# A change to a kernel

A Trainium2 kernel in raw Bass. Each change is traced through the code before it is run; then its result is given, and at the end why.

## The kernel

This version passes the check below. Parts that the changes do not touch are left out, as marked.

~~~python
import numpy as np
import concourse.bass as bass
import concourse.mybir as mybir
F32 = mybir.dt.float32
F32R = mybir.dt.float32r
U32 = mybir.dt.uint32
ALU = mybir.AluOpType
ACT = mybir.ActivationFunctionType
AX = mybir.AxisListType
P = 128
BATCH, SEQ, D = 2, 1024, 256
KEYS, DC = 64, 192
# ... lines 13 to 18 left out
NBLK = BATCH * SEQ // T
BPB = SEQ // T
KC = D // P
PAIRS = HEADS // 2
PW = 2 * HD
GPC = P // PW
MXW = 2 * HEADS
CK = DC // 2
# ... lines 27 to 31 left out
SCALE = float(HD) ** -0.5
DPAIRS = PAIRS // 2
# ... lines 34 to 38 left out
WIDTHS = {"wq": KC * D, "ga": KC * GA, "w1": KC * F1, "w2": NF1 * D, "lb": DFF, "wi": KC * DFF, "wo": NFF * D}
CHUNKS = {"wq": KC, "ga": KC, "w1": KC, "w2": NF1, "lb": 1, "wi": KC, "wo": NFF}
HIGH_ORDER = ["wq", "w1", "w2", "wi", "ga", "lb", "wo"]
# ... lines 42 to 49 left out
def build(nc, io):
    sb = lambda name, shape, dt=F32: nc.alloc_sbuf_tensor(name, [shape[0], int(np.prod(shape[1:]))], dt)
    sems = {}
    def sem(name):
        if name not in sems:
            sems[name] = nc.alloc_semaphore(name)
        return sems[name]
    def r3(t, a, lo=0, hi=None, rows=P):
        v = t[0:rows, lo:hi] if hi is not None else t[0:rows, lo:]
        return v.rearrange("p (a n) -> p a n", a=a)
    def pair(name, a, width):
        return tuple(r3(sb(f"{name}_{hl}", [P, width], F32R), a) for hl in "hl")
    def here():
        return -(-nc.sbuf_base // 32) * 32
    def over(name, shape, dt, offset):
        return nc.alloc_sbuf_tensor_at(name, [shape[0], int(np.prod(shape[1:]))], dt, offset=offset)
    room = here()
    hid_h = sb("hid_h", [P, NFF * T], F32R)
    hid_l_at = here()
    hid_l = sb("hid_l", [P, NFF * T], F32R)
    r1 = over("r1", [P, NFF * T], F32, hid_l_at)
    HH, HL, R1 = r3(hid_h, NFF), r3(hid_l, NFF), r3(r1, NFF)
    XTC = pair("xtc", KC, KC * T)
    AT = pair("at", 2, 2 * T)
    ET = pair("et", 1, P)
    ET_END = pair("et_end", 1, P)
    x2, x3, x4 = (sb(n, [P, NT * D]) for n in ("x2", "x3", "x4"))
    X2, X3, X4 = (r3(t, NT) for t in (x2, x3, x4))
    room_end = nc.sbuf_base
    XTF = pair("xtf", KC, KC * T)
    am = sb("am", [P, 3 * T])
    xn2 = sb("xn2", [P, NT * D])
    wh, wl, raw = {}, {}, {}
    for n, width in WIDTHS.items():
        wh[n] = sb(n + "_h", [P, width], F32R)
        at = here()
        wl[n] = sb(n + "_l", [P, width], F32R)
        raw[n] = over("raw_" + n, [P, width], F32, at)
    WH = {n: r3(wh[n], CHUNKS[n]) for n in WIDTHS}
    WL = {n: r3(wl[n], CHUNKS[n]) for n in WIDTHS}
    def views(t, parts):
        out, at = {}, 0
        for n, width in parts:
            out[n] = t[:, at:at + width]
            at += width
        return out
    first = sb("first", [P, sum(n for _, n in FIRST)])
    kept = sb("kept", [P, sum(n for _, n in KEPT)])
# ... lines 98 to 103 left out
    ks = sb("ks", [SROWS, BATCH * KV_S], F32R)
    KS = r3(ks, BATCH * PAIRS, rows=SROWS)
    kb = sb("kb", [P, BATCH * KV_B], F32R)
    KB = r3(kb, BATCH * KC)
    v0 = sb("v0", [P, BATCH * D])
# ... lines 109 to 112 left out
    vv_h, vv_l = sb("vv_h", [P, BATCH * 2 * D], F32R), sb("vv_l", [P, BATCH * 2 * D], F32R)
    VV = (r3(vv_h, 2 * BATCH), r3(vv_l, 2 * BATCH))
    v1 = sb("v1", [P, BATCH * D])
    v1t = sb("v1t", [P, BATCH * D])
# ... lines 117 to 121 left out
    gb = sb("gb", [P, BATCH * KEYS])
    xin, xr, xmid, xg, xn1 = (sb(n, [P, NT * D]) for n in ("xin", "xr", "xmid", "xg", "xn1"))
    XIN, XMID, XG = r3(xin, NT), r3(xmid, NT), r3(xg, NT)
# ... lines 125 to 129 left out
    hs_at = here()
# ... lines 131 to 136 left out
    MX = r3(mx, NT)[:, :, 0:HEADS]
    ex = sb("ex", [P, PAIRS * T])
    EX = r3(ex, PAIRS)
    rec, o32 = sb("rec", [P, KC * T]), sb("o32", [P, KC * T])
    REC, O32 = r3(rec, KC), r3(o32, KC)
    lnst = {j: (sb(f"st{j}", [P, NT * 6]), sb(f"mv{j}", [P, NT * 2]), sb(f"ve{j}", [P, NT]), sb(f"nm{j}", [P, NT]),
                sb(f"rs{j}", [P, NT]), sb(f"nmr{j}", [P, NT])) for j in (1, 2, 3, 4)}
    lg, srt, srtd, srte = (sb(n, [P, NT * EXPERTS]) for n in ("lg", "srt", "srtd", "srte"))
    idx = sb("idx", [P, NT * EXPERTS], U32)
    idxf = sb("idxf", [P, NT * EXPERTS])
    gsum, grec, gnum, gate = (sb(n, [P, NT]) for n in ("gsum", "grec", "gnum", "gate"))
    sc1 = sb("sc1", [P, NT * KEYS])
    SC1 = r3(sc1, NT)
    mx1, sum1, rec1 = (sb(n, [P, NT]) for n in ("mx1", "sum1", "rec1"))
    place = [room]
    def temp(name, shape, dt=F32):
        n = int(np.prod(shape[1:]))
        t = over(name, shape, dt, place[0])
        place[0] += -(-4 * n // 32) * 32
        assert place[0] <= room_end, (name, place[0] - room_end)
        return t
    a1 = temp("a1", [CK, 2 * D + 2 * BATCH * KEYS])
    kv0 = temp("kv0", [CK, 2 * D + 2 * BATCH * 2 * KEYS])
    kv1 = temp("kv1", [CK, 2 * 2 * D])
    vrows = temp("vrows", [P, sum(n for _, n in VROWS)])
    vmask, bvrow0 = (views(vrows, VROWS)[n] for n, _ in VROWS)
    passing = temp("passing", [P, sum(n for _, n in PASSING)])
    bvrow1, wq1t = (views(passing, PASSING)[n] for n, _ in PASSING)
    kt1 = temp("kt1", [P, KC * P])
    kt0_h, kt0_l = temp("kt0_h", [P, KC * P], F32R), temp("kt0_l", [P, KC * P], F32R)
    kd_h, kd_l = temp("kd_h", [P, BATCH * KC * P], F32R), temp("kd_l", [P, BATCH * KC * P], F32R)
    CTX, CTXD, WK1, WV1 = 2 * D, 2 * D, 0, 2 * D
    dr_kd = [[nc.dram_tensor(f"dr_kd{hl}{b}", (P, KC * P), F32, kind="Internal").ap() for b in range(BATCH)]
             for hl in "hl"]
    psT, psI, psS, psP = (nc.alloc_psum_tensor(n, [P, 1024], F32) for n in ("psT", "psI", "psS", "psP"))
    T_, I_, S_, P_ = (lambda k, t=t: t[:, 512 * k:512 * k + 512] for t in (psT, psI, psS, psP))
    BANKS = (I_(0), I_(1), S_(0), S_(1))
    TURN, SCORES, ETS = (T_(0), S_(0)), (T_(1), S_(1)), (ET, ET_END)
    as32 = lambda ap: ap.bitcast(F32)
    x_v = io["x"].rearrange("(b p t) d -> b p t d", p=P, t=NT)
    out_v = io["out"].rearrange("(b p t) d -> b p t d", p=P, t=NT)
    S = sem
    block = nc.Block()
    with block:
        @block.sync
        def _(sp):
            def load_x(b):
                if b > 0:
                    sp.wait_ge(S("ln1_xh"), b * NT)
                    sp.wait_ge(S("xres"), b)
                sp.dma_start(XIN, x_v[b]).then_inc(S("x_in"), 16)
            def stack_q(b, r, groups=range(GPC)):
                half = (0, 1, 0)[r]
                sp.wait_ge(S("ql" if half else "qh"), (b + 1) * KC)
                for g in groups:
                    dst = stack[PW * r:PW * r + PW, :].rearrange("p (m g n) -> p m g n", m=KC, g=GPC)[:, :, g, :]
                    sp.dma_start(as32(dst), as32(QU[half][PW * g:PW * g + PW, :, :])).then_inc(S(f"qstack{r}"), 16)
            def keys_out(hl, b):
                sp.wait_ge(S("kd_h" if hl == 0 else "kd_l"), KC)
                at = slice(b * KC * P, (b + 1) * KC * P)
                sp.dma_start(dr_kd[hl][b], as32((kd_h, kd_l)[hl][:, at])).then_inc(S(f"kd_out{hl}"), 16)
            def keys_in(hl, r, b):
                dst = as32(ks[PW * r:PW * r + PW, b * KV_S:(b + 1) * KV_S])
                sp.dma_start(dst.rearrange("p (m g n) -> p m g n", g=GPC, n=P),
                             dr_kd[hl][b].rearrange("(g p) (m n) -> p m g n", g=GPC, n=P)).then_inc(S(f"ks{b}"), 16)
# ... lines 202 to 215 left out
            stack_q(0, 0)
            stack_q(0, 1, (0, 1))
            load_x(1)
            for r in range(3):
                sp.wait_ge(S(f"qstack{r}"), 16 * GPC)
            load("w2")
            load("ga")
            load("wi")
            keys_out(0, 1)
            keys_out(1, 1)
            load("lb")
            load("wo")
            sp.dma_start(late[:, :], io["late"]).then_inc(S("ld_late"), 16)
            sp.dma_start(kv1[:, :], io["kv1"]).then_inc(S("ld_passing"), 16)
            sp.dma_start(passing[:, :], io["passing"]).then_inc(S("ld_passing"), 16)
            sp.dma_start(GWR[:, :, KEYS:KEYS + D], io["wc"].rearrange("p (c n) -> p c n", c=KC)).then_inc(S("ld_wc"), 16)
            sp.wait_ge(S("kd_out0"), 32)
            keys_in(0, 0, 1)
            keys_in(0, 1, 1)
            sp.wait_ge(S("kd_out1"), 32)
            keys_in(1, 2, 1)
            for b in range(1, NBLK):
                if b > 1:
# ... lines 239 to 245 stand in the diff
        @block.tensor
        def _(pe):
            mm = nc.tensor.matmul
            def three(out, lhs, rhs, chunks, passes=range(3), start=True, stop=True, **kw):
                n = len(chunks)
                for q in passes:
                    a, b = ((0, 0), (1, 0), (0, 1))[q]
                    for k, c in enumerate(chunks):
                        last = mm(out, lhs(a, c), rhs(b, c), start=start and q == 0 and k == 0,
                                  stop=stop and q == 2 and k == n - 1, **kw)
                return last
            def passes(parts, chunks, pairs, start, stop):
                for a, b in pairs:
                    for i, (out, lhs, rhs) in enumerate(parts):
                        for k, c in enumerate(chunks):
                            last = mm(out, lhs(a, c), rhs(b, c), start=start and (a, b) == pairs[0] and i == 0 and k == 0,
                                      stop=stop and k == len(chunks) - 1, skip_group_check=True)
                return last
            def w(name, m, n=P):
                return lambda a, c: (WH, WL)[a][name][:, c, m:m + n]
# ... lines 266 to 276 left out
            def a_queries(b, high=True, low=True):
                parts = [(P_(0)[:, m * T:(m + 1) * T], w("wq", m * P), x_of(XTA)) for m in range(KC)]
                if high:
# ... lines 280 to 285 left out
                if low:
# ... lines 287 to 300 left out
            def a_max_transposes(b, bank=P_(1)):
                pe.wait_ge(S("mx"), (b + 1) * NT)
                if b > 1:
                    pe.wait_ge(S("x1"), b)
# ... lines 305 to 307 left out
            def a_scores(b, d):
                if d == 0:
                    if b % BPB == 0:
                        pe.wait_ge(S(f"ks{b // BPB}"), 16 * 3)
                        pe.wait_ge(S("ks_ind"), b // BPB + 1)
                    for r in range(3):
                        pe.wait_ge(S(f"qstack{r}"), (b + 1) * 16 * GPC)
                    pe.wait_ge(S("mstack"), (b + 1) * NT)
                if d >= 2:
                    pe.wait_ge(S("ex"), b * DPAIRS + d - 1)
                for k in range(2):
                    last = mm(S_(d % 2)[:, k * T:(k + 1) * T], KS[:, b // BPB * PAIRS + 2 * d + k, :],
                              QS[:, 2 * d + k, :], start=True, stop=True)
                last.then_inc(S("sc"), 1)
            def a_attend(b, m, bank=None):
                bank = P_(m) if bank is None else bank
                if m == 0 and b % BPB == 0:
                    pe.wait_ge(S("v0_ready"), b // BPB + 1)
                    pe.wait_ge(S("ld_kept"), 16)
                at = b // BPB * D
                for d in (2 * m, 2 * m + 1):
                    pe.wait_ge(S("ex"), b * DPAIRS + d + 1)
                    for c in (2 * d, 2 * d + 1):
                        rows = slice(PW * (c % GPC), PW * (c % GPC) + PW)
                        mm(bank[rows, 0:T], v0[:, at + c * PW:at + (c + 1) * PW], EX[:, c, :], start=True, stop=True)
                        last = mm(bank[rows, T:2 * T], ones_pair, EX[:, c, :], start=True, stop=True)
                last.then_inc(S("pv"), 1)
            def a_hidden(b, u, banks=S_, high=True, low=True):
                parts = [(banks(u)[:, k * T:(k + 1) * T], w("w1", (2 * u + k) * P), x_of(OA)) for k in range(2)]
                if high:
# ... lines 338 to 342 left out
                if low:
# ... lines 344 to 356 left out
            def f_gate(b, h):
                if b == 0:
                    pe.wait_ge(S("lo_w"), 4)
                if h is not None:
                    pe.wait_ge(S("ql"), (h + 1) * KC)
# ... lines 362 to 371 left out
            def f_base(b, u, bank=None):
                if u == 0:
                    if b == 0:
                        pe.wait_ge(S("lo_wp"), 2)
                        pe.wait_ge(S("lo_w"), 3)
                    else:
                        pe.wait_ge(S("x2"), b * NT)
                if bank is None:
                    bank = I_(u % 2)
                    if u >= 2:
                        pe.wait_ge(S("hid"), b * NDF + u - 1)
                for k in range(2):
                    three(bank[:, k * T:(k + 1) * T], w("wi", (2 * u + k) * P), x_of(XTF), range(KC),
                          start=k == 0, stop=False, skip_group_check=True)
            def f_lora(b, u, which, signal, bank=None):
                bank = I_(u % 2) if bank is None else bank
# ... lines 388 to 399 left out
            def f_second(b, u, bank=None):
                pe.wait_ge(S("r1"), b * NDF + u + 1)
                f_lora(b, u, 1, "second_ps", bank)
            def f_out(b, t, high=True, low=True):
                if t == 0:
                    if b == 0:
                        pe.wait_ge(S("lo_wp"), 4)
                    pe.wait_ge(S("hidh"), (b + 1) * NDF)
                part = [(I_(0)[:, t * D:(t + 1) * D], x_of((HH, HL), t * P, P), w("wo", 0, D))]
                if high:
                    passes(part, range(NFF), ((0, 0), (0, 1)), t == 0, False)
                if low:
                    pe.wait_ge(S("hidl"), (b + 1) * NDF)
                    last = passes(part, range(NFF), ((1, 0),), False, True)
                    if t == NT - 1:
                        last.then_inc(S("x2_ps"), 1)
# ... lines 416 to 446 left out
            def fold_turn():
                pe.wait_ge(S("v1"), 1)
                for b in range(BATCH):
# ... lines 450 to 460 left out
            def fold_values():
                pe.wait_ge(S("v1t"), 1)
                pe.wait_ge(S("gw"), 1)
                for b in range(BATCH):
# ... lines 465 to 468 left out
            def keys0():
                pe.wait_ge(S("ld_a1"), 16)
                for m in range(KC):
                    for k in range(2):
                        last = mm(I_(0)[:, m * P:(m + 1) * P], a1[:, k * D + m * P:k * D + (m + 1) * P],
# ... lines 474 to 480 left out
            def constant_row():
                pe.wait_ge(S("ld_wo"), 16)
                for f in range(NFF):
                    last = mm(T_(0)[:, 0:D], cols[:, BI + f:BI + f + 1].broadcast_to([P, P]),
                              raw["wo"][:, f * D:(f + 1) * D], start=f == 0, stop=f == NFF - 1)
                last.then_inc(S("crow_ps"), 1)
            def keys1():
                pe.wait_ge(S("ld_passing"), 32)
                for m in range(KC):
                    for k in range(2):
                        last = mm(I_(0)[:, m * P:(m + 1) * P], kv1[:, WK1 + k * D + m * P:WK1 + k * D + (m + 1) * P],
                                  a1[:, CTX + k * P:CTX + (k + 1) * P], start=k == 0, stop=k == 1)
                last.then_inc(S("kt1_ps"), 1)
            def values1():
                for b in range(BATCH):
                    last = values(T_(1)[:, b * D:(b + 1) * D], kv1[:, WV1:WV1 + 2 * D], b)
                last.then_inc(S("v1_ps"), 1)
            def folded_keys():
                pe.wait_ge(S("kt1"), 1)
                pe.wait_ge(S("ld_passing"), 32)
                for m in range(KC):
                    for k in range(KC):
                        last = mm(T_(0)[:, m * P:(m + 1) * P], wq1t[:, k * D + m * P:k * D + (m + 1) * P],
                                  kt1[:, k * P:(k + 1) * P], start=k == 0, stop=k == 1)
                for k in range(KC):
                    last = mm(T_(0)[:, KC * P:(KC + 1) * P], cols[:, BQ1 + k:BQ1 + k + 1].broadcast_to([P, P]),
                              kt1[:, k * P:(k + 1) * P], start=k == 0, stop=k == 1)
                last.then_inc(S("gb_ps"), 1)
            def last_f_out(b):
                for a, c, signal in ((0, 0, "hidh"), (0, 1, None), (1, 0, "hidl")):
                    for t in range(NT):
                        for f in range(NFF):
                            if signal and t == 0 and f % 2 == 0:
                                pe.wait_ge(S(signal), b * NDF + f // 2 + 1)
                            last = mm(P_(t)[:, 0:D], (HH, HL)[a][:, f, t * P:(t + 1) * P],
                                      (WH, WL)[c]["wo"][:, f, :], start=a == 0 and c == 0 and f == 0,
# ... lines 517 to 519 left out
            def filler(bank, count):
                for _ in range(count):
                    mm(bank[:, 0:T], zeros[:, 0:P], zeros[:, :], start=True, stop=True)
            def drain(f, c):
# ... lines 524 to 526 left out
                f_base(f, 2, BANKS[2])
# ... lines 528 to 530 left out
                f_base(f, 3, BANKS[3])
# ... lines 532 to 534 left out
                for u in range(NDF):
                    f_second(f, u, BANKS[u])
                last_f_out(f)
            def end(b):
                pe.wait_ge(S("z"), b * NT)
                for t in range(NT):
                    pe.wait_ge(S("x2"), b * NT + t + 1)
                    for c in range(KC):
                        last = nc.tensor.transpose(TURN[t][:, c * P:(c + 1) * P], X2[:, t, c * P:(c + 1) * P], ident)
                    last.then_inc(S("ln3_T"), 1)
                for t in range(NT):
                    pe.wait_ge(S("ln3_l"), b + t + 1)
                    three(SCORES[t][:, 0:SY], x_of(XTC, t * P, P), folded_weights(b), range(KC)).then_inc(S("sc1_ps"), 1)
                for t in range(NT):
                    pe.wait_ge(S("ex1"), b + t + 1)
                    nc.tensor.transpose(TURN[t][0:KEYS, 0:P], SC1[:, t, :], ident).then_inc(S("ex1T"), 1)
                at = b // BPB * 2
                for t in range(NT):
                    pe.wait_ge(S("el"), b + t + 1)
                    for q, (x, y_) in enumerate(((0, 0), (1, 0), (0, 1))):
# ... lines 555 to 562 stand in the diff
                filler(T_(0), 2)
                transposes(1, 1, T_(1))
                filler(T_(0), 2)
                a_queries(1, low=False)
                a_hidden(0, 0, I_, low=False)
                a_queries(1, high=False)
                a_hidden(0, 0, I_, high=False)
                a_hidden(0, 1, I_)
                a_out(0, 0)
                pe.wait_ge(S("ex"), DPAIRS)
                a_row_scores(1, 0)
                a_row_scores(1, 1, T_)
                a_out(0, 1)
                a_max_transposes(1, S_(0))
# ... lines 577 to 603 stand in the diff
                f_base(0, 2)
                a_hidden(1, 1)
                f_first(0, 2)
                f_base(0, 3)
                a_queries(2)
                f_second(0, 2)
                f_first(0, 3)
                a_out(1, 0)
                a_row_scores(2, 0)
                a_out(1, 1)
                f_second(0, 3)
                pe.wait_ge(S("g_in"), BATCH + 1)
                fold_turn()
                fold_means()
                f_out(0, 0)
                a_row_scores(2, 1)
                f_out(0, 1, low=False)
                fold_values()
                pe.wait_ge(S("gw"), 1)
                transposes(2, 1, T_(1))
                f_out(0, 1, high=False)
# ... lines 625 to 628 left out
                f_base(1, 0)
                f_base(1, 1)
            def body(a, f, c, h):
                a_scores(a, 0)
                a_scores(a, 1)
# ... lines 634 to 638 left out
                a_scores(a, 2)
                a_attend(a, 0)
                f_second(f, 0)
                c_transpose(c)
                f_second(f, 1)
                a_scores(a, 3)
                f_base(f, 2)
                c_attend(c)
                a_attend(a, 1)
                f_first(f, 2)
                f_base(f, 3)
                f_second(f, 2)
                f_first(f, 3)
                a_hidden(a, 0)
                if h is not None:
                    pe.wait_ge(S("z"), (c + 1) * NT)
                    transposes(1, h, T_(1))
                a_hidden(a, 1)
                if h is not None:
                    a_queries(h)
                f_second(f, 3)
                a_out(a, 0)
# ... lines 661 to 671 stand in the diff
                f_gate(a, h)
                c_turn(f)
                f_base(a, 0)
                f_base(a, 1)
            pe.wait_ge(S("consts"), 3)
            filler(P_(1), 4)
            keys0()
            filler(P_(1), 3)
            pe.wait_ge(S("ld_first"), 16)
            transposes(1, 0, T_(1))
            filler(P_(1), 2)
            a_queries(0)
            filler(P_(1), 2)
            a_row_scores(0, 0)
            pe.wait_ge(S("kt0_l"), KC)
            a_row_scores(0, 1, I_)
            pe.wait_ge(S("ld_kv0"), 16)
            values(T_(0)[:, 0:D], kv0, 0).then_inc(S("v0_ps"), 1)
            filler(P_(1), 2)
            a_max_transposes(0)
            values(T_(1)[:, 0:D], kv0, 1).then_inc(S("v0_ps"), 1)
            filler(I_(0), 5)
# ... lines 694 to 700 left out
        def _(act):
            A = nc.scalar.activation
            def normalise(j, b, src):
                act.wait_ge(S(f"ln{j}_nmr"), b + 1)
                for t in range(NT):
                    A(XN[j][:, t, :], src[:, t, :], ACT.Identity, scale=lnst[j][4][:, t:t + 1],
                      bias=lnst[j][5][:, t:t + 1]).then_inc(S(f"ln{j}_xh"), 1)
            def high(j, b, dst, bank):
# ... lines 709 to 721 left out
            def exps(b, d):
                act.wait_ge(S("sc"), b * DPAIRS + d + 1)
                A(EX[:, 2 * d:2 * d + 2, :], S_(d % 2).rearrange("p (k n) -> p k n", k=2), ACT.Exp,
                  scale=SCALE).then_inc(S("ex"), 1)
            def attended(b, m):
                act.wait_ge(S("o32"), b * KC + m + 1)
                A(OA[0][:, m, :], O32[:, m, :], ACT.Identity).then_inc(S("oh"), 1)
# ... lines 729 to 743 left out
            def first_relu(b, u, bank=None):
                bank = I_(u % 2) if bank is None else bank
                act.wait_ge(S("first_ps"), b * NDF + u + 1)
                for k in range(2):
                    f = 2 * u + k
                    last = A(R1[:, f, :], bank[:, k * T:(k + 1) * T], ACT.Relu, bias=cols[:, BI + f:BI + f + 1])
                last.then_inc(S("r1"), 1)
            def sum_high(b, u):
                act.wait_ge(S("hid"), b * NDF + u + 1)
                A(HH[:, 2 * u:2 * u + 2, :], R1[:, 2 * u:2 * u + 2, :], ACT.Identity).then_inc(S("hidh"), 1)
# ... lines 754 to 772 left out
            def stack_q(half, r, g):
                dst = stack[PW * r:PW * r + PW, :].rearrange("p (m g n) -> p m g n", m=KC, g=GPC)[:, :, g, :]
                act.dma_start(as32(dst), as32(QU[half][PW * g:PW * g + PW, :, :])).then_inc(S(f"qstack{r}"), 16)
            def high_weights(n):
                act.wait_ge(S("ld_" + n), 16)
                A(wh[n][:, :], raw[n][:, :], ACT.Identity).then_inc(S("hi_w"), 1)
            def folded_in():
                act.wait_ge(S("gb_ps"), 1)
                for b in range(BATCH):
                    A(GWR[:, :, b * (KEYS + D):b * (KEYS + D) + KEYS],
                      T_(0)[:, 0:KC * P].rearrange("p (c b k) -> p c b k", c=KC, b=BATCH)[:, :, b, :],
                      ACT.Identity).then_inc(S("g_in"), 1)
                A(gb[:, :], T_(0)[:, KC * P:(KC + 1) * P], ACT.Identity).then_inc(S("g_in"), 1)
            def drain(f, c):
# ... lines 787 to 789 left out
                first_relu(f, 0, BANKS[0])
                first_relu(f, 1, BANKS[1])
                weights_high(c)
                first_relu(f, 2, BANKS[2])
                first_relu(f, 3, BANKS[3])
                for u in range(NDF):
                    sum_high(f, u)
# ... lines 797 to 807 left out
                    act.wait_ge(S("mx1"), b + t + 1)
                    A(SC1[:, t, :], SC1[:, t, :], ACT.Exp, bias=mx1[:, t:t + 1]).then_inc(S("ex1"), 1)
                    A(YB[b // BPB][:, t, :], SCORES[t][:, at:at + D], ACT.Identity).then_inc(S("y"), 1)
                    act.wait_ge(S("ex1T"), b + t + 1)
                    A(ETS[t][0][0:KEYS, 0, :], TURN[t][0:KEYS, 0:P], ACT.Identity).then_inc(S("eh"), 1)
                act.wait_ge(S("x4"), b + 1)
                act.dma_start(out_v[b][:, 0, :], X4[:, 0, :]).then_inc(S("stored"), 16)
            def first_body():
                for d in range(DPAIRS):
                    exps(0, d)
                normalise(1, 1, XIN)
                high(1, 1, XTA, T_(1))
                attended(0, 0)
                high_weights("w2")
                attended(0, 1)
                high_weights("wi")
                hidden(0, 0, I_)
                hidden_high(0, 0)
                queries(1)
                hidden(0, 1, I_)
# ... lines 828 to 855 stand in the diff
                hidden_high(1, 1)
                first_relu(0, 3)
                act.wait_ge(S("v1t_ps"), 1)
                A(v1t[:, :], T_(0), ACT.Identity).then_inc(S("v1t"), 1)
                sum_high(0, 2)
                sum_high(0, 3)
                act.wait_ge(S("gw"), 1)
                A(gw_h[:, :], gw[:, :], ACT.Identity).then_inc(S("gw_h"), 1)
                normalise(2, 1, XMID)
                act.wait_ge(S("vw_ps"), 1)
                A(VV[0][:, 1:2 * BATCH:2, :], T_(0).rearrange("p (b n) -> p b n", b=BATCH), ACT.Identity).then_inc(
                    S("vv_h"), 1)
                high(2, 1, XTF, T_(1))
                maxima(2)
                high(3, 0, XTC, T_(0))
                sorted_exps(1)
            def body(a, f, c, h):
                exps(a, 0)
                lora_high(f)
                exps(a, 1)
                linear(c)
                weights_exp(c)
                first_relu(f, 0)
                first_relu(f, 1)
                exps(a, 2)
                weights_high(c)
                sum_high(f, 0)
                exps(a, 3)
                if h is not None:
                    normalise(1, h, XIN)
                sum_high(f, 1)
                attended(a, 0)
                first_relu(f, 2)
                attended(a, 1)
                first_relu(f, 3)
                if h is not None:
                    high(1, h, XTA, T_(1))
# ... lines 893 to 898 left out
                sum_high(f, 2)
                sum_high(f, 3)
                normalise(2, a, XMID)
                high(2, a, XTF, T_(1))
                if h is not None:
                    maxima(h)
                high(3, f, XTC, T_(0))
# ... lines 906 to 910 left out
            high_weights("wq")
            act.wait_ge(S("kt0_ps"), 1)
            act.wait_ge(S("ld_first"), 16)
            for m in range(KC):
                A(kt0_h[:, m * P:(m + 1) * P], I_(0)[:, m * P:(m + 1) * P], ACT.Identity,
                  bias=cols[:, BK0 + m:BK0 + m + 1]).then_inc(S("kt0_h"), 1)
            normalise(1, 0, XIN)
            high(1, 0, XTA, T_(1))
            high_weights("w1")
            queries(0)
            act.wait_ge(S("qh"), KC)
            for g in range(GPC):
                stack_q(0, 2, g)
            act.wait_ge(S("ql"), KC)
            for g in (2, 3):
                stack_q(1, 1, g)
# ... lines 927 to 934 left out
        def _(dve):
# ... lines 936 to 953 left out
            def low(j, b, dst, bank):
# ... lines 955 to 957 left out
            def queries_low(b):
                dve.wait_ge(S("qh"), (b + 1) * KC)
                for m in range(KC):
                    V.scalar_tensor_tensor(out=QU[1][:, m, :], in0=P_(0)[:, m * T:(m + 1) * T],
                                           scalar=cols[:, BQ + m:BQ + m + 1], in1=as32(QU[0][:, m, :]),
                                           op0=ADD, op1=SUB).then_inc(S("ql"), 1)
# ... lines 964 to 966 left out
            def attended(b, m, bank=None):
                bank = P_(m) if bank is None else bank
                dve.wait_ge(S("pv"), b * KC + m + 1)
                V.reciprocal(REC[:, m, :], bank[:, T:2 * T]).then_inc(S("rec"), 1)
                dve.wait_ge(S("rec"), b * KC + m + 1)
                V.tensor_tensor(O32[:, m, :], bank[:, 0:T], REC[:, m, :], MULT).then_inc(S("o32"), 1)
            def first_residual(b):
# ... lines 974 to 977 left out
                V.tensor_tensor(xmid[:, :], P_(1), xr[:, :], ADD).then_inc(S("x1"), 1)
# ... lines 979 to 1015 left out
            def hidden_sum(b, u, bank=None):
                bank = I_(u % 2) if bank is None else bank
# ... lines 1018 to 1023 left out
            def second_residual(b, bank=I_(0)):
# ... lines 1025 to 1136 left out
                    dve.wait_ge(S("z"), b * NT + t + 1)
                    V.scalar_tensor_tensor(out=X4[:, t, :], in0=YB[b // BPB][:, t, :], scalar=lnst[4][4][:, t:t + 1],
                                           in1=X3[:, t, :], op0=MULT, op1=ADD).then_inc(S("x4"), 1)
            def first_body():
                dve.wait_ge(S("x_in"), 2 * 16)
                norm_stats(1, 1, XIN)
                attended(0, 0)
                attended(0, 1)
                low(1, 1, XTA, T_(1))
                low_weights("wi", 1, 2)
                queries_low(1)
                row_max(1, 0)
                row_max(1, 1, psT)
                first_residual(0)
                dve.wait_ge(S("x1"), 1)
                norm_stats(2, 0, XMID)
                low_weights("ga")
                low_weights("lb")
                constant()
                low(2, 0, XTF, T_(1))
# ... lines 1157 to 1170 stand in the diff
                low(1, 2, XTA, T_(1))
                dve.wait_ge(S("ld_wc"), 16)
                V.tensor_tensor(GWR[:, :, KEYS:KEYS + D], GWR[:, :, KEYS:KEYS + D],
                                late[:, D:2 * D].unsqueeze(1).broadcast_to([P, KC, D]), ADD).then_inc(S("wc_sum"), 1)
                hidden_sum(0, 2)
                queries_low(2)
                row_max(2, 0)
                hidden_sum(0, 3)
                first_residual(1)
                dve.wait_ge(S("x1"), 2)
                norm_stats(2, 1, XMID)
                dve.wait_ge(S("gw_mean"), 1)
                V.tensor_tensor(GWR, GWR, T_(1)[:, 0:GW].unsqueeze(1).broadcast_to([P, KC, GW]), SUB).then_inc(
                    S("gw"), 1)
                row_max(2, 1)
                low(2, 1, XTF, T_(1))
                dve.wait_ge(S("vv_h"), 2)
                V.tensor_tensor(VV[1][:, 1:2 * BATCH:2, :], T_(0).rearrange("p (b n) -> p b n", b=BATCH),
                                as32(VV[0][:, 1:2 * BATCH:2, :]), SUB).then_inc(S("vv_l"), 1)
                second_residual(0)
# ... lines 1191 to 1195 left out
                low(3, 0, XTC, T_(0))
                moments(3, 0)
                gates(1)
            def body(a, f, c, h):
                lora_low(f)
                weights_shift(c)
                if h is not None:
                    dve.wait_ge(S("x_in"), (h + 1) * 16)
                    norm_stats(1, h, XIN)
# ... lines 1205 to 1208 left out
                attended(a, 0)
                attended(a, 1)
# ... lines 1211 to 1215 left out
                if h is not None:
                    low(1, h, XTA, T_(1))
# ... lines 1218 to 1222 left out
                dve.wait_ge(S("x1"), a + 1)
# ... lines 1224 to 1227 left out
                low(2, a, XTF, T_(1))
# ... lines 1229 to 1232 left out
                low(3, f, XTC, T_(0))
                moments(3, f)
                gates(a)
            def low_weights(n, k=0, parts=1):
                dve.wait_ge(S("hi_w"), HIGH_ORDER.index(n) + 1)
                at = slice(k * WIDTHS[n] // parts, (k + 1) * WIDTHS[n] // parts)
                V.tensor_tensor(wl[n][:, at], raw[n][:, at], as32(wh[n][:, at]), SUB).then_inc(S("lo_w"), 1)
            def diagonal(kd, kt, signal):
                for m in range(KC):
                    V.tensor_tensor(
                        kd[:, :].rearrange("p (b m h k) -> p b m h k", b=BATCH, m=KC, h=2)[:, :, m],
                        as32(kt[:, m * P:(m + 1) * P]).rearrange("p (b k) -> p b k", b=BATCH).unsqueeze(2).broadcast_to(
                            [P, BATCH, 2, KEYS]),
                        pmask.unsqueeze(1).unsqueeze(3).broadcast_to([P, BATCH, 2, KEYS]), MULT).then_inc(S(signal), 1)
# ... lines 1247 to 1252 left out
            def constant():
                dve.wait_ge(S("crow_ps"), 1)
# ... lines 1255 to 1258 left out
                V.tensor_tensor(r3(kt1, KC), I_(0)[:, 0:KC * P].rearrange("p (m n) -> p m n", m=KC),
                                cols[:, BK1:BK1 + KC].unsqueeze(2).broadcast_to([P, KC, P]), ADD).then_inc(S("kt1"), 1)
            def values_bias():
                dve.wait_ge(S("ld_passing"), 32)
                dve.wait_ge(S("v1_ps"), 1)
                V.tensor_tensor(r3(v1, BATCH), T_(1).rearrange("p (b n) -> p b n", b=BATCH),
                                bvrow1.unsqueeze(1).broadcast_to([P, BATCH, D]), ADD).then_inc(S("v1"), 1)
# ... lines 1266 to 1270 left out
            norm_stats(1, 0, XIN)
            low_weights("wq")
            dve.wait_ge(S("kt0_h"), KC)
            for m in range(KC):
                V.scalar_tensor_tensor(out=kt0_l[:, m * P:(m + 1) * P], in0=I_(0)[:, m * P:(m + 1) * P],
                                       scalar=cols[:, BK0 + m:BK0 + m + 1], in1=as32(kt0_h[:, m * P:(m + 1) * P]),
                                       op0=ADD, op1=SUB).then_inc(S("kt0_l"), 1)
            diagonal(kd_h, kt0_h, "kd_h")
            low(1, 0, XTA, T_(1))
            dve.wait_ge(S("kt0_l"), KC)
            diagonal(kd_l, kt0_l, "kd_l")
            V.tensor_tensor(r3(kb, BATCH * KC)[:, 0:KC, :].rearrange("p m (h k) -> p m h k", h=8),
                            as32(kt0_h[:, :]).rearrange("p (m b k) -> p m b k", m=KC, b=BATCH)[:, :, 0].unsqueeze(
# ... lines 1284 to 1291 left out
            low_weights("w1")
# ... lines 1293 to 1301 left out
        def _(pool):
            G_ = nc.gpsimd
            def scale(j, b):
                _, _, ve, nm, rs, nmr = lnst[j]
                pool.wait_ge(S(f"ln{j}_ve"), (b + 1) * (2 if j < 3 else 1))
                G_.tensor_tensor(rs[:, :], ve[:, :], mhalf[:, :], ALU.pow).then_inc(S(f"ln{j}_rs"), 1)
                if j > 2:
                    return
                pool.wait_ge(S(f"ln{j}_rs"), b + 1)
                G_.tensor_tensor(nmr[:, :], nm[:, :], rs[:, :], ALU.mult).then_inc(S(f"ln{j}_nmr"), 1)
# ... lines 1312 to 1324 left out
            def gated(b):
# ... lines 1326 to 1328 left out
                pool.wait_ge(S("x1"), b + 1)
                pool.wait_ge(S("gc"), b + 1)
                G_.tensor_tensor(xg[:, :], xg[:, :], xmid[:, :], ALU.add).then_inc(S("xg"), 1)
            def residual(b):
                if b > 0:
                    pool.wait_ge(S("x1"), b)
                pool.wait_ge(S("x_in"), (b + 1) * 16)
                G_.tensor_tensor(r3(xr, NT), XIN, b2row.unsqueeze(1).broadcast_to([P, NT, D]), ALU.add).then_inc(
                    S("xres"), 1)
            def drain(f, c):
                gated(f)
                for u in range(NDF):
                    sum_low(f, u)
                scale(4, c)
            def end(b):
                for j in (3, 4):
                    _, _, ve, _, rs, _ = lnst[j]
                    for t in range(NT):
                        pool.wait_ge(S(f"ln{j}_ve"), b + t + 1)
                        G_.tensor_tensor(rs[:, t:t + 1], ve[:, t:t + 1], mhalf[:, t:t + 1], ALU.pow).then_inc(
                            S(f"ln{j}_rs"), 1)
            def first_body():
                scale(1, 1)
                attended_low(0, 0)
                attended_low(0, 1)
                low_weights("w2", 0, 1)
                hidden_low(0, 0)
                hidden_low(0, 1)
# ... lines 1357 to 1373 stand in the diff
                sum_low(0, 3)
                scale(2, 1)
                residual(2)
                scale(3, 0)
            def body(a, f, c, h):
                if h is not None:
                    scale(1, h)
                gated(f)
                sum_low(f, 0)
                sum_low(f, 1)
                attended_low(a, 0)
                attended_low(a, 1)
                hidden_low(a, 0)
                hidden_low(a, 1)
                scale(4, c)
                sum_low(f, 2)
                sum_low(f, 3)
                scale(2, a)
                if h is not None:
                    residual(h)
                scale(3, f)
            def low_weights(n, k, parts):
                pool.wait_ge(S("hi_w"), HIGH_ORDER.index(n) + 1)
                at = slice(k * WIDTHS[n] // parts, (k + 1) * WIDTHS[n] // parts)
                G_.tensor_tensor(wl[n][:, at], raw[n][:, at], as32(wh[n][:, at]), ALU.subtract).then_inc(S("lo_wp"), 1)
            pool.wait_ge(S("consts"), 4)
            scale(1, 0)
# ... lines 1401 to 1413 left out
            pool.wait_ge(S("kt0_h"), KC)
            for m in range(KC):
                last = G_.tensor_tensor(
                    KB[:, KC + m, :].rearrange("p (h k) -> p h k", h=8),
                    as32(kt0_h[:, m * P + KEYS:(m + 1) * P]).unsqueeze(1).broadcast_to([P, 8, KEYS]),
# ... lines 1419 to 1426 left out
IN = ["x", "a1", "first", "kept", "wq", "kv0", "vrows", "kv1", "passing", "w1", "w2", "ga", "lb", "late", "wi", "wo",
      "wc"]
def kernel(x, ctx_768, **w):
# ... lines 1430 to 1434 left out
    def crows(a):
        a = np.asarray(a)
        return a.reshape(2, CK, a.shape[1]).transpose(1, 0, 2).reshape(CK, -1)
# ... lines 1438 to 1456 left out
    ct = np.asarray(ctx_768).reshape(BATCH * KEYS, DC).T.reshape(2, CK, BATCH, KEYS).transpose(1, 0, 2, 3)
    arrays = {
        "x": np.asarray(x).reshape(BATCH * SEQ, D),
        "a1": side([crows(w["L0_xattn_Wk"]), ct.reshape(CK, -1)]),
        "kv0": side([crows(w["L0_xattn_Wv"]), np.concatenate([ct, ct], axis=3).reshape(CK, -1)]),
        "kv1": side([crows(w["L1_xattn_Wk"]), crows(w["L1_xattn_Wv"])]),
# ... lines 1463 to 1471 left out
        "wi": rows(np.asarray(w["L0_ffn_wi"]).T), "wo": rows(np.asarray(w["L0_ffn_wo"]).T),
# ... lines 1473 to 1479 left out
    io["out"] = nc.dram_tensor("out", (BATCH * SEQ, D), F32, kind="ExternalOutput").ap()
    build(nc, io)
    r = run_bass_kernel_spmd(nc, [feeds], core_ids=[0])
    return r.results[0]["out"].reshape(BATCH, SEQ, D)
~~~

## The check

Each version is built for the chip and then run in the instruction-level simulator with its race detector on. The run must end, and the outputs must be finite and agree with the reference within bounds. A version can fail by a data race, a semaphore race, a deadlock, NaN or inf, wrong values, a read of memory that it has not written, or a refusal by the build. The simulator fills memory that was never written with NaN and refuses most reads of bytes that still belong to an earlier tile.

## Change 1, to the kernel above

~~~diff
--- before.py
+++ after.py
@@ -239,7 +239,7 @@
                     load_x(b)
                 stack_q(b, 0)
                 stack_q(b, 2)
-                stack_q(b, 1)
+                stack_q(b, 1, (0, 1) if b == 1 else range(GPC))
             sp.wait_ge(S("x4"), NBLK + 1)
             sp.dma_start(out_v[NBLK - 1][:, 1, :], X4[:, 1, :]).then_inc(S("stored"), 16)
             sp.wait_ge(S("stored"), 16 * (NBLK + 1))
@@ -555,8 +555,12 @@
                         last = mm(P_(t), ETS[t][x][0:KEYS, 0, :], VV[y_][0:KEYS, at:at + 2, :], start=q == 0, stop=q == 2)
                     last.then_inc(S("p1"), 1)
             def first_body():
-                for d in range(DPAIRS):
+                a_scores(0, 0)
+                a_scores(0, 1)
+                for d in (2, 3):
+                    filler(I_(0), 2)
                     a_scores(0, d)
+                filler(I_(0), 2)
                 a_attend(0, 0)
                 a_attend(0, 1)
                 pe.wait_ge(S("v0"), BATCH)
@@ -577,27 +581,28 @@
                 constant_row()
                 keys1()
                 transposes(2, 0, T_(1))
+                filler(I_(1), 4)
                 a_scores(1, 0)
                 a_scores(1, 1)
                 f_gate(0, 1)
+                pe.wait_ge(S("kt1"), 1)
+                f_base(0, 0)
                 a_scores(1, 2)
                 a_scores(1, 3)
                 pe.wait_ge(S("crow"), 1)
                 a_attend(1, 0, T_(0))
-                values1()
-                pe.wait_ge(S("kt1"), 1)
-                f_base(0, 0)
                 f_lora_transposes(0)
-                pe.wait_ge(S("x1"), 1)
-                a_attend(1, 1)
                 f_base(0, 1)
             def second_body():
                 f_first(0, 0)
                 f_first(0, 1)
+                pe.wait_ge(S("x1"), 1)
+                a_attend(1, 1)
+                f_second(0, 0)
+                f_second(0, 1)
+                values1()
                 pe.wait_ge(S("o32"), KC + 1)
                 folded_keys()
-                f_second(0, 0)
-                f_second(0, 1)
                 a_hidden(1, 0)
                 pe.wait_ge(S("v1"), 1)
                 transposes(1, 2, T_(1))
@@ -661,11 +666,12 @@
                 if h is not None:
                     a_row_scores(h, 0)
                 a_out(a, 1)
-                f_out(f, 0)
+                f_out(f, 0, low=False)
                 if h is not None:
                     a_row_scores(h, 1)
                 f_out(f, 1, low=False)
                 transposes(2, a, T_(1))
+                f_out(f, 0, high=False)
                 f_out(f, 1, high=False)
                 if h is not None:
                     a_max_transposes(h)
@@ -828,28 +834,33 @@
                 hidden_high(0, 1)
                 high_weights("ga")
                 high_weights("lb")
+                act.wait_ge(S("ql"), 2 * KC)
+                for g in (2, 3):
+                    stack_q(1, 1, g)
                 maxima(1, S_(0))
-                high_weights("wo")
                 normalise(2, 0, XMID)
                 high(2, 0, XTF, T_(1))
-                for d in range(DPAIRS):
-                    exps(1, d)
+                exps(1, 0)
+                exps(1, 1)
                 sorted_exps(0)
+                exps(1, 2)
+                exps(1, 3)
             def second_body():
                 lora_high(0)
+                high_weights("wo")
+                first_relu(0, 0)
+                first_relu(0, 1)
+                normalise(1, 2, XIN)
+                attended(1, 0)
+                sum_high(0, 0)
+                attended(1, 1)
+                sum_high(0, 1)
                 act.wait_ge(S("v1"), 1)
                 A(VV[0][:, 0:2 * BATCH:2, :], r3(v1, BATCH), ACT.Identity).then_inc(S("vv_h"), 1)
-                first_relu(0, 0)
-                attended(1, 0)
-                first_relu(0, 1)
                 folded_in()
-                attended(1, 1)
-                normalise(1, 2, XIN)
-                sum_high(0, 0)
                 hidden(1, 0)
                 hidden_high(1, 0)
                 high(1, 2, XTA, T_(1))
-                sum_high(0, 1)
                 first_relu(0, 2)
                 hidden(1, 1)
                 queries(2)
@@ -1157,14 +1168,14 @@
                 experts(0)
                 gates(0)
             def second_body():
-                values_bias()
                 lora_low(0)
-                attended(1, 0, T_(0))
-                attended(1, 1)
                 dve.wait_ge(S("x_in"), 3 * 16)
                 norm_stats(1, 2, XIN)
+                attended(1, 0, T_(0))
                 hidden_sum(0, 0)
+                attended(1, 1)
                 hidden_sum(0, 1)
+                values_bias()
                 dve.wait_ge(S("vv_h"), 1)
                 V.tensor_tensor(VV[1][:, 0:2 * BATCH:2, :], r3(v1, BATCH), as32(VV[0][:, 0:2 * BATCH:2, :]),
                                 SUB).then_inc(S("vv_l"), 1)
@@ -1357,17 +1368,16 @@
                 low_weights("wi", 0, 2)
                 scale(2, 0)
                 residual(1)
-                pool.wait_ge(S("crow_ps"), 1)
-                low_weights("wo", 0, 2)
-                low_weights("wo", 1, 2)
             def second_body():
                 pool.wait_ge(S("crow"), 1)
                 gated(0)
+                scale(1, 2)
+                low_weights("wo", 0, 2)
                 attended_low(1, 0)
                 attended_low(1, 1)
-                scale(1, 2)
                 sum_low(0, 0)
                 sum_low(0, 1)
+                low_weights("wo", 1, 2)
                 hidden_low(1, 0)
                 hidden_low(1, 1)
                 sum_low(0, 2)
~~~

### Trace

1. Hunks in order.
 - SP: `stack_q(1, 1)` keeps groups 0 and 1 (`stack`, `qstack1`).
 - PE `first_body`: fillers on I_(0) and I_(1); `f_base(0, 0)` and the `kt1` wait move up; `values1()` and `a_attend(1, 1)` leave.
 - PE `second_body`: `x1` wait, `a_attend(1, 1)`, both `f_second` calls and `values1()` now stand before `folded_keys()`.
 - PE `body`: the low pass of `f_out(f, 0)` moves after `transposes(2, a)`.
 - ACT: groups 2 and 3 of the stack; `high_weights("wo")` later; `first_relu(0, 0)` and `first_relu(0, 1)` no longer follow `wait_ge(S("v1"), 1)`.
 - DVE: `values_bias()` after `hidden_sum(0, 1)`.
 - Pool: the two `wo` halves move later and the `crow_ps` wait is removed.

2. Stack split. Is a group lost or counted early? `KC` is 2. SP issues groups 0 and 1 with half 1, and ACT issues groups 2 and 3 with half 1 after `act.wait_ge(S("ql"), 2 * KC)`, which is 4. Block 0 gives `qstack1` four increments of 16 (GPC = 4, since groups 0 to 3 are named), and block 1 gives four more, reaching 128. `a_scores(1, 0)` waits for `2 * 16 * GPC` = 128. Block 0's readers of the stack precede `a_queries(1)` on PE, and `qh` and `ql` follow that. The Trainium skill (TensorE page) has matmuls complete in program order. The stack split closes.

3. Fillers. Before `a_scores(0, 2)` they write I_(0). That bank's earlier readers are the kt0 copies and `row_max(0, 1)` on I_. The scores before the fillers wait on `mstack`, which follows from the row maxima through `mx`. The filler on I_(1) follows `a_out(0, 1)` and `keys1()`; the hidden readers of I_(1) had to finish before `a_out`. The precise waits of `a_out` are in lines left out, so these rest on the data dependency.

4. `f_base(0, 0)` on I_(0). Does it overwrite the keys result before DVE has read it? `keys1()` writes I_(0); DVE reads it in `kt1 ... .then_inc(S("kt1"), 1)`. The new `pe.wait_ge(S("kt1"), 1)` stands just before `f_base(0, 0)`. It waits for `lo_wp` 2 and `lo_w` 3: Pool gives `w2` and half of `wi`, both before `second_body`. The wait on `kt1` settles I_(0).

5. Weights. `raw["wo"]` has the bytes of `wl["wo"]`, and `constant_row()` reads it. Pool no longer waits on `crow_ps`, but `pool.wait_ge(S("crow"), 1)` heads its `second_body`, and `constant()` waits on `crow_ps` before the later DVE work; the line that raises `crow` is left out. HIGH_ORDER puts `wo` last, so `hi_w` 7 still means `wo`. The `lo_wp` order is `w2`, `wi`, `wo`, `wo`, and `f_out(0, 0)` waits for 4.

6. Could the new order deadlock? `f_second(0, 0)` needs `r1` 1; ACT reaches `first_relu(0, 0)` after `lora_high` and `wo`, needing `first_ps` 1, already issued. DVE `attended(1, 0)` needs `pv` 3 from `first_body`, then `hidden_sum(0, 0)` needs `second_ps` 1, then `attended(1, 1)` needs `pv` 4, issued before `f_second`. ACT `normalise(1, 2)` needs Pool `scale(1, 2)`, which needs DVE `norm_stats(1, 2)`, early on DVE. `values_bias` needs `v1_ps`, given after `f_second(0, 1)`. No cycle appears.

7. Banks. `a_attend(1, 0, T_(0))` is read by `attended(1, 0, T_(0))`, and `folded_keys()` writes T_(0) only after `o32` reaches `KC + 1` = 3. `a_attend(1, 1)` on P_(1) keeps its `x1` wait. `values1()` writes T_(1) and `transposes(1, 2, T_(1))` waits `v1` 1. PSUM is ordered in what is printed.

8. Inputs of the moved `values1()`. It reads `kv1[:, WV1:WV1 + 2 * D]`, and `kv1` is a `temp` laid over `room`. Do its bytes survive until the new place? Offsets relative to `room`, with D = 256:
 - T = 256, since NT is 2 (out is stored as `[:, 0, :]` and `[:, 1, :]`). NFF = 8, since NDF is 4 with two chunks each.
 - `hid_h`: 8 * 256 * 4 = 8192 bytes, 0 to 8192. `hid_l` and `r1`: 8192 to 16384, chunk f at 8192 + 1024 f.
 - `a1`: 768 floats, 0 to 3072. `kv0`: 1024 floats, 3072 to 7168. `kv1`: 1024 floats, 7168 to 11264.
 - WV1 = 512 floats, so the values weights lie at 9216 to 11264. These are exactly R1 chunks 1 and 2, on partitions 0 to 95.

9. Who writes R1 chunks 1 and 2 before or during the read? `first_relu(0, 0)` writes `R1[:, f, :]` for f = 0, 1 and `first_relu(0, 1)` writes f = 2, 3. Before the change `values1()` stood in `first_body`, ahead of `f_first(0, 0)` on PE; relus needed `first_ps`, so the reads were over. Now PE runs `f_first(0, 0)`, `f_first(0, 1)`, `a_attend(1, 1)`, `f_second(0, 0)`, `f_second(0, 1)`, `values1()`. Each `f_second` waits `r1` 1 and 2. So both relus have certainly overwritten chunks 1 and 2 with activations before `values1()` reads them. The relu writes are ordered before the read, so by themselves they give wrong finite values.

10. Is there also an unordered write? `hidden_sum(0, 0)` on DVE takes the second product and gives `hid`; `sum_high` waits for `hid` and then reads R1, so the sum has to land in R1 (its body is left out). It is released by `f_second(0, 0)` giving `second_ps`. `values1()` waits for nothing from DVE after that, and `hidden_sum` waits for nothing from `values1()`. The DVE write of chunk 1 (9216 to 10240) and the PE read of `kv1` at the same bytes are unordered, and chunk 2 is likewise with `hidden_sum(0, 1)`. Pool's `sum_low(0, 0)` writes HL, the same bytes, also without a wait on `v1_ps`. The skill's overview page says engines run in parallel unless a semaphore stands between them.

11. Remaining places. `folded_keys()` reads `wq1t` beyond `vrows`; the width is left out, so its overlap cannot be formed. The split `f_out(f, 0)` leaves I_(0) without a second start: `start` needs t == 0 in the high pass, and the low passes carry False. It closes.

12. Weighing. The overwritten weights make the second layer's values wrong on every schedule. The same bytes carry unordered accesses by PE against DVE and Pool, and the race detector would meet those while the run is under way, before any comparison of outputs. The forecast is a data race on the `kv1` / `r1` bytes, with wrong values second.

Verdict before the run: it fails with a data race (chance of passing: 4 in 100).

### Result

The version read memory that it had not written, or went out of bounds.

~~~text
RuntimeError: Attempt to read data for sbuf tensor kv1_60 (id: 124) accessed memory that's potentially conflicting with
  - r1_49 (line 65, 
~~~

## Trying a fix

Steps 8 and 9 found this: the refused `kv1_60` read (id 124) is `values1()`, after relus wrote `r1_49` over its bytes. Line 65 is the allocation in `over`; the rest is cut. The read must precede `f_first(0, 0)`, so only that call returns to `first_body`.

~~~diff
--- before.py
+++ after.py
@@ -592,4 +592,5 @@
                 pe.wait_ge(S("crow"), 1)
                 a_attend(1, 0, T_(0))
+                values1()
                 f_lora_transposes(0)
                 f_base(0, 1)
@@ -601,5 +602,4 @@
                 f_second(0, 0)
                 f_second(0, 1)
-                values1()
                 pe.wait_ge(S("o32"), KC + 1)
                 folded_keys()
~~~

Both first relus wait for `first_ps`, raised after `values1()` in PE order, which also orders the later R1 and HL writes. T_(1) must now hold the values until the late `values_bias()`; `transposes(1, 2, T_(1))` still waits for `v1`. `bvrow1` starts at 12288 or later, past chunks 0 to 3, and ACT waits for `v1` before `first_relu(0, 2)`. Left-out bank uses and another fault hidden by the first remain the risk; passing is likely. Chance of passing: 86 in 100.

The patched version passed the check.

The run confirms that the kernel with `values1()` back in `first_body` passes; it was not run on a chip. The patch cures the fault and gives up only the later place of `values1()`. "must precede `f_first(0, 0)`" is too strict: it holds only while `kv1` shares bytes with `r1` and the relus wait for nothing but `first_ps`. Moving `kv1` clear of those bytes is another place to mend. So is a place for `values1()` after `f_first(0, 0)` but before `f_second(0, 0)`, with ACT waiting for `v1_ps` ahead of `first_relu(0, 0)`. "`bvrow1` starts at 12288 or later" guesses at left-out widths. No hunk was tested alone.

## Why change 1 failed

The deciding rule is the check's refusal of a read of bytes that belong to another tile; the message names the read of `kv1` and the conflicting `r1`. Each `f_second` passes its `r1` wait before `values1()` in the failing version, so the read meets `r1`'s bytes on every schedule.

Before the change, `values1()` stood ahead of `f_first(0, 0)` on PE, and the relus need `first_ps` from those later matmuls. The code settles that a chip would be harmed: layer-1 values would be computed from activations.

The trace in hindsight. The bytes and the order in steps 8 and 9 are right; step 9's consequence, "so by themselves they give wrong finite values", is not what this check shows. It assumed that the simulator hands over the bytes, though the check refuses such a read. No comparison of outputs is reached.

Step 12 then put "a data race on the `kv1` / `r1` bytes" first. The PE read meets overwritten bytes on every schedule, because of the `r1` waits, so the refusal of that read belonged in the forecast.

Step 10 also rests on bodies of `hidden_sum` and `sum_low` that are not printed, so its race is likely only, and the run did not report it. In the patched version the bytes are still shared, but `values1()` is ahead of `f_first(0, 0)` on PE, and the writes of steps 9 and 10 depend on the products that follow.

To carry over. When an instruction is moved later past a wait on another tensor's writer, compute the byte ranges of its overlaid inputs. If that wait proves the bytes overwritten before the read, and the read is one of the most that this checker refuses, forecast the refusal of the read ahead of wrong values.
